# A change to a kernel

A Trainium2 kernel in raw Bass. Each change is traced through the code before it is run; then its result is given, and at the end why.

## The inputs

From the reference program:

~~~python
kernel_name = 'mk_dlrm_tower_d1_rec_r8_5430c8'
~~~

The reference program's inputs, by name, type and shape:

~~~text
dense_ctx: float32 [512, 16]
ids: int32 [512, 39]
tbl_0: float32 [1250, 16]
tbl_1: float32 [1250, 16]
tbl_2: float32 [1000, 16]
tbl_3: float32 [12500, 16]
tbl_4: float32 [125000, 16]
tbl_5: float32 [1250, 16]
tbl_6: float32 [1000, 16]
tbl_7: float32 [12500, 16]
tbl_8: float32 [12500, 16]
tbl_9: float32 [125000, 16]
tbl_10: float32 [125000, 16]
tbl_11: float32 [125000, 16]
tbl_12: float32 [12500, 16]
tbl_13: float32 [125000, 16]
tbl_14: float32 [1250, 16]
tbl_15: float32 [1250, 16]
tbl_16: float32 [1000, 16]
tbl_17: float32 [125000, 16]
tbl_18: float32 [1000, 16]
tbl_19: float32 [1250, 16]
tbl_20: float32 [12500, 16]
tbl_21: float32 [125000, 16]
tbl_22: float32 [1000, 16]
tbl_23: float32 [125000, 16]
tbl_24: float32 [1000, 16]
tbl_25: float32 [12500, 16]
tbl_26: float32 [1000, 16]
tbl_27: float32 [1000, 16]
tbl_28: float32 [12500, 16]
tbl_29: float32 [1250, 16]
tbl_30: float32 [1250, 16]
tbl_31: float32 [125000, 16]
tbl_32: float32 [1000, 16]
tbl_33: float32 [1000, 16]
tbl_34: float32 [1250, 16]
tbl_35: float32 [1250, 16]
tbl_36: float32 [1000, 16]
tbl_37: float32 [1250, 16]
tbl_38: float32 [1250, 16]
W_top1: float32 [400, 512]
b_top1: float32 [512]
W_top2: float32 [512, 256]
b_top2: float32 [256]
W_top3: float32 [256, 1]
L0_rec_W0: float32 [128, 1521]
L0_rec_b0: float32 [128]
L0_rec_W1: float32 [128, 4992]
L0_rec_b1: float32 [128]
L0_rec_W2: float32 [128, 4992]
L0_rec_b2: float32 [128]
~~~

## The kernel

This version passes the check below. Parts that the changes do not touch are left out, as marked.

~~~python
import concourse.bass as bass
from concourse import mybir
from contextlib import ExitStack
import numpy as np
F32 = mybir.dt.float32
F32R = mybir.dt.float32r
I32 = mybir.dt.int32
ALU = mybir.AluOpType
ACT = mybir.ActivationFunctionType
AX = mybir.AxisListType
VOCAB = [1250, 1250, 1000, 12500, 125000, 1250, 1000, 12500, 12500, 125000, 125000, 125000, 12500,
         125000, 1250, 1250, 1000, 125000, 1000, 1250, 12500, 125000, 1000, 125000, 1000, 12500, 1000,
         1000, 12500, 1250, 1250, 125000, 1000, 1000, 1250, 1250, 1000, 1250, 1250]
B, NF, D, H = 512, 39, 16, 128
CTX = 16
T1, T2 = 512, 256
P = 128
TB = P // D
TG = 4
GB = TB * TG
NG = B // GB
NJ = 40
PG = 2
# ... lines 24 to 38 stand in the diff
D_SLOTS, V_SLOTS, G_SLOTS = ([k for k in range(NBK) if KIND[k] == x] for x in "DVG")
assert len(V_SLOTS) == 3 and len(G_SLOTS) == 3 and LAST4 in G_SLOTS[0:2]
N_ACT = len(V_SLOTS) + len(G_SLOTS)
STEPS = [(5, 5), (6, 6), (7, 7), (9, 9), ('V', 9), ('G', 9), ('A', 9), ('F', 9), ('H', 9)]
DONE, n = {}, 0
for what, _ in STEPS:
# ... lines 45 to 96 stand in the diff
            return es.enter_context(nc.sbuf_tensor(name, shape, dt))
        def pb(name):
            return es.enter_context(nc.psum_tensor(name, [P, 512], F32))
        def sem(name):
# ... lines 101 to 114 stand in the diff
        sv = [scaled[:, i, :] for i in range(3)]
        sg = [scaled[:, 3 + i, :] for i in range(3)]
        gsum = [scaled[:, 6 + i, :] for i in range(2)]
        acc = sb("acc", [P, 512])
        acc_b = sb("acc_b", [P, 512])
        x2 = sb("x2", [P, 2, H])
        rows = [sb("rows", [P, QF, D]), sb("rows_second", [P, QF, D])]
# ... lines 122 to 128 stand in the diff
        first_sb = sb("first_sb", [P, QF], I32)
        idx = sb("idx", [P, 2, QF], I32)
        ident = sb("ident", [P, P])
        bmask = sb("bmask", [P, TB])
# ... lines 133 to 163 stand in the diff
        s_gadd = sem("s_gadd")
        s_chain = sem("s_chain")
        s_outer = sem("s_outer")
        s_outer_sb = sem("s_outer_sb")
        s_w2 = sem("s_w2")
# ... lines 169 to 175 left out
        s_h1ps = sem("s_h1ps")
        s_h1 = sem("s_h1")
        s_h2ps = sem("s_h2ps")
        s_h2 = sem("s_h2")
        s_yps = sem("s_yps")
# ... lines 181 to 238 stand in the diff
        @block.sync
        def _(sp):
            sp.dma_start(ids_sb[:, :], ids).then_inc(s_ids, 16)
            sp.dma_start(first_sb[:, :], first_row).then_inc(s_ids, 16)
            sp.dma_start(ident[:, :], ident_in).then_inc(s_const, 16)
            sp.dma_start(bmask[:, :], bmask_in).then_inc(s_const, 16)
            sp.dma_start(bias[:, 0:1], b0).then_inc(s_const, 16)
            sp.dma_start(bias[:, 1:2], b2).then_inc(s_const, 16)
            sp.dma_start(bias[:, 4:8], bt1).then_inc(s_const, 16)
            sp.dma_start(bias[:, 8:10], bt2).then_inc(s_const, 16)
            sp.dma_start(bias[:, 10:12], wt3).then_inc(s_const, 16)
            sp.dma_start(sg[G_SLOTS.index(LAST4)][:, 3 * H:4 * H], b1.broadcast_to((P, H))).then_inc(s_const, 16)
# ... lines 251 to 258 stand in the diff
            sp.dma_start(wt2_sb, wt2).then_inc(s_top, 16)
            sp.dma_start(ctx_sb[:, :], ctx_t).then_inc(s_top, 16)
            sp.wait_ge(s_ysb, 1)
            sp.dma_start(out, acc[0:1, 0:B]).then_inc(s_out, 16)
# ... lines 263 to 280 stand in the diff
                if k < 4:
                    for i in range(4):
# ... lines 283 to 292 stand in the diff
                        last = nc.tensor.transpose(
                            ps[:, t * 2 * HALF1:t * 2 * HALF1 + HALF1 + QF],
# ... lines 295 to 321 stand in the diff
                pe.wait_ge(s_chain, count(g, TG * CHAIN, (t + 1) * CHAIN))
                pe.wait_ge(s_embd, n + 1)
                if not (isinstance(n, int) and n == 0):
                    pe.wait_ge(s_outer_sb, n)
                nc.tensor.matmul(ps_g[:, 0:TB * NJ], x2[:, t % 2, :],
                                 embd[:, :, :].rearrange("p b j -> p (b j)"),
                                 start=True, stop=True).then_inc(s_outer, 1)
# ... lines 329 to 349 stand in the diff
                        pe.wait_ge(s_x1, count(g, 2, 1))
                    if not (first and s < YB):
                        tb, kb = divmod((s - YB) % NS, NBK)
                        gb = g if s >= YB else g - 1
                        if KIND[kb] == "D":
                            pe.wait_ge(s_chain, count(gb, TG * CHAIN, tb * CHAIN + DONE[kb]))
                        else:
                            n = sum(KIND[i] != "D" for i in range(kb + 1))
                            pe.wait_ge(s_scaled, count(gb, TG * N_ACT, tb * N_ACT + n))
                    f, m = fields_of(k)
                    o = y[s % YB][:, 0:m * H]
                    if first and t == 0:
                        pe.wait_ge(s_w1lo, k + 1)
                    hi = x1_hi[:, par, t * P:(t + 1) * P]
                    lo = x1_lo[:, par, t * P:(t + 1) * P]
                    nc.tensor.matmul(o, hi, w_hi[:, f * H:(f + m) * H], start=True, stop=False)
# ... lines 366 to 382 stand in the diff
                body(pair * 2 + 2, 0)
            body(NG - 1, 1, last=True)
            def h1_early(m):
                c = slice(m * P, (m + 1) * P)
                nc.tensor.matmul(h1_ps[m][:, :], wt1_sb[:, 0, c], x_sum0, start=True, stop=False)
# ... lines 388 to 399 stand in the diff
            for m in range(4):
                nc.tensor.matmul(h1_ps[m][:, :], wt1_sb[:, 1, m * P:(m + 1) * P], outer[:, NF, :],
                                 start=False, stop=False)
            def fields3(j, half, start=False, stop=False):
                pe.wait_ge(s_w2lo, j + 3)
# ... lines 405 to 421 left out
            for m in range(2):
                for c in range(4):
                    pe.wait_ge(s_h1, c + 1)
                    last = nc.tensor.matmul(h2_ps[m][:, :], wt2_sb[:, c, m * P:(m + 1) * P], scaled[:, c, :],
                                            start=(c == 0), stop=(c == 3))
                last.then_inc(s_h2ps, 1)
            for c in range(2):
                pe.wait_ge(s_h2, c + 1)
                last = nc.tensor.matmul(ps_g[0:1, :], bias[:, 10 + c:11 + c], scaled[:, 6 + c, :],
                                        start=(c == 0), stop=(c == 1))
# ... lines 432 to 461 stand in the diff
                if y_before is not None:
# ... lines 463 to 470 stand in the diff
                nc.scalar.copy(outer[:, :, bass.ds(n * TB, TB)],
                               ps_g[:, 0:TB * NJ].rearrange("p (b j) -> p j b", b=TB)).then_inc(s_outer_sb, 1)
# ... lines 473 to 492 stand in the diff
                        outer_out(g if t else g - 1, (t - 1) % TG)
# ... lines 494 to 500 stand in the diff
                    if KIND[k] == "V":
                        v = V_SLOTS.index(k)
                        dst = sv[v]
                        if not fresh:
                            after = DONE[D_SLOTS[0]] if v == 0 else DONE["V"]
                            act.wait_ge(s_chain, count(g, TG * CHAIN, (t - 1) * CHAIN + after))
                    else:
                        v = G_SLOTS.index(k)
                        dst = sg[v]
                        if not fresh:
                            act.wait_ge(s_gadd, count(g, TG * 2, (t - 1) * 2 + (1 if v < 2 else 2)))
                    for i in range(m):
                        last_i = nc.scalar.mul(dst[:, i * H:(i + 1) * H], y[s % YB][:, i * H:(i + 1) * H],
                                               embs[:, par, t, f + i:f + i + 1])
# ... lines 515 to 533 stand in the diff
                body(pair * 2 + 1, 1)
                body(pair * 2 + 2, 0)
            act.wait_ge(s_x1, 2 * NG)
            nc.scalar.activation(x_sum0, z0[:, :], ACT.Identity, bias=b0x, scale=1.0).then_inc(s_z, 1)
            body(NG - 1, 1, last=True)
            outer_out(NG - 1, TG - 1)
            def high3(j, half, free=None):
# ... lines 541 to 543 left out
                nc.scalar.copy(w2_hi_flat[:, c], w2_raw[:, bass.ds(j * H, 3 * H)]).then_inc(s_w2hi, 1)
                for i in range(3):
                    nc.scalar.copy(o_hi[3 * half + i],
                                   outer_flat[:, bass.ds((j + i) * B, B)]).then_inc(s_ohi, 1)
            act.wait_ge(s_w2, 16)
            act.wait_ge(s_l0, NCH * NG)
            act.wait_ge(s_outer_sb, NG * TG)
            act.wait_ge(s_y, NS * NG)
# ... lines 552 to 557 left out
            act.wait_ge(s_l2, NF)
            nc.scalar.activation(x_sum2, ps_x1[:, :], ACT.Identity, bias=b2x, scale=1.0).then_inc(s_z, 1)
            for m in range(4):
                act.wait_ge(s_h1ps, m + 1)
                nc.scalar.activation(scaled[:, m, :], h1_ps[m][:, :], ACT.Relu, bias=bias[:, 4 + m:5 + m],
                                     scale=1.0).then_inc(s_h1, 1)
            for m in range(2):
                act.wait_ge(s_h2ps, m + 1)
                nc.scalar.activation(scaled[:, 6 + m, :], h2_ps[m][:, :], ACT.Relu, bias=bias[:, 8 + m:9 + m],
# ... lines 567 to 589 stand in the diff
                                               in1=x1_hi[:, par, :].bitcast(F32), op0=ALU.add,
                                               op1=ALU.subtract).then_inc(s_x1, 1)
                nc.vector.reduce_sum(z0[:, bass.ds(g1 * GB, GB)],
                                     ps_x1[:, :].rearrange("p (b d) -> p b d", d=D),
                                     axis=AX.X).then_inc(s_x1, 1)
            def body(g, par, first=False, last=False):
                for s in range(NS):
                    t, k = divmod(s, NBK)
                    base = t * CHAIN
                    def chained(n):
# ... lines 600 to 612 stand in the diff
                            bank = y[(t * NBK + step) % YB]
                            dve.wait_ge(s_y, count(g, NS, t * NBK + step + 1))
                            start = step == D_SLOTS[0]
                            if start:
                                a = sum(KIND[i] != "D" for i in range(V_SLOTS[0] + 1))
                                dve.wait_ge(s_scaled, count(g, TG * N_ACT, t * N_ACT + a))
                            for i in range(m):
# ... lines 620 to 624 left out
                                nc.vector.scalar_tensor_tensor(
                                    out=acc[:, b], in0=bank[:, b], scalar=embs[:, par, t, f + i:f + i + 1],
                                    in1=sv[0][:, b] if start else acc[:, b],
                                    op0=ALU.mult, op1=ALU.add).then_inc(s_chain, 1)
                        elif step == "V":
                            a = sum(KIND[i] != "D" for i in range(V_SLOTS[2] + 1))
                            dve.wait_ge(s_scaled, count(g, TG * N_ACT, t * N_ACT + a))
                            chained(0)
                            nc.vector.tensor_tensor(acc_b[:, :], sv[1], sv[2], ALU.add).then_inc(s_chain, 1)
                        elif step == "G":
                            dve.wait_ge(s_gadd, count(g, TG * 2, t * 2 + 2))
                            chained(DONE["V"])
                            nc.vector.tensor_tensor(acc_b[:, :], acc_b[:, :], gsum[1],
                                                    ALU.add).then_inc(s_chain, 1)
                        elif step == "A":
                            chained(DONE["G"])
                            nc.vector.tensor_tensor(acc[:, :], acc[:, :], acc_b[:, :],
                                                    ALU.add).then_inc(s_chain, 1)
                        elif step == "F":
                            chained(DONE["A"])
                            nc.vector.tensor_tensor(acc_b[:, 0:256], acc[:, 0:256], acc[:, 256:512],
                                                    ALU.add).then_inc(s_chain, 1)
                        else:
                            chained(DONE["F"])
                            tile_before = count(g, TG, t - 1)
                            if not (isinstance(tile_before, int) and tile_before <= 0):
# ... lines 651 to 661 stand in the diff
                nc.vector.tensor_tensor(w_lo[:, c], w1_raw[:, c], w_hi[:, c].bitcast(F32),
# ... lines 663 to 685 stand in the diff
                body(pair * 2 + 2, 0)
            body(NG - 1, 1, last=True)
            def low3(j, half):
                for i in range(3):
                    dve.wait_ge(s_ohi, j + (i + 1))
                    nc.vector.tensor_tensor(o_lo[3 * half + i], outer_flat[:, bass.ds((j + i) * B, B)],
                                            o_hi[3 * half + i].bitcast(F32), ALU.subtract).then_inc(s_olo, 1)
# ... lines 693 to 697 left out
        def _(pool):
            def row_numbers(at, buffer):
                pool.sem_inc(s_pool_passed)
                nc.gpsimd.tensor_tensor(idx[:, buffer, :], ids_sb[:, bass.ds(at, QF)], first_sb[:, :],
                                        ALU.add).then_inc(s_idx, 2)
            def gather(buffer, i):
# ... lines 704 to 706 left out
                ).then_inc(s_rows[buffer], 16)
            def block_diagonal(g, par, t):
# ... lines 709 to 711 left out
                nc.gpsimd.tensor_tensor(embd[:, :, :],
                                        embs[:, par, t, :].unsqueeze(1).broadcast_to((P, TB, NJ)),
                                        bmask[:, :].unsqueeze(2).broadcast_to((P, TB, NJ)),
                                        ALU.mult).then_inc(s_embd, 1)
            def add(g, t, which, first):
                slot = G_SLOTS[which + 1]
                a = sum(KIND[i] != "D" for i in range(slot + 1))
                pool.wait_ge(s_scaled, count(g, TG * N_ACT, t * N_ACT + a))
                if which == 0:
                    if not (first and t == 0):
                        pool.wait_ge(s_gadd, count(g, TG * 2, t * 2))
                    nc.gpsimd.tensor_tensor(gsum[0], sg[0], sg[1], ALU.add).then_inc(s_gadd, 1)
                else:
                    pool.wait_ge(s_gadd, count(g, TG * 2, t * 2 + 1))
                    if not (first and t == 0):
# ... lines 727 to 733 stand in the diff
                        block_diagonal(g, par, i)
                    elif what == "add":
                        add(g, i // 2, i % 2, first)
                    elif last:
                        continue
# ... lines 739 to 763 stand in the diff
                body(pair * 2 + 1, 1)
                body(pair * 2 + 2, 0)
            body(NG - 1, 1, last=True)
            pool.wait_ge(s_rows[0], 16 * QF * (NIDX // PG - 1) - 16 * (QF - N_EVEN))
            def weights3(j, half, threes):
                c = slice(3 * half * H, 3 * (half + 1) * H)
                pool.wait_ge(s_w2hi, threes)
                pool.sem_inc(s_pool_passed)
                nc.gpsimd.tensor_tensor(w2_lo_flat[:, c], w2_raw[:, bass.ds(j * H, 3 * H)],
                                        w2_hi_flat[:, c].bitcast(F32), ALU.subtract).then_inc(s_w2lo, 3)
# ... lines 774 to 777 left out
def _layout(inputs):
# ... lines 779 to 782 left out
    ids = ids.reshape(NIDX // PG, GB2, 2, QF).transpose(2, 1, 0, 3).reshape(P, NIDX // PG * QF)
    first = np.zeros(NJ, np.int32)
    first[0:NF] = np.cumsum([0] + VOCAB[:-1])
    first_row = np.repeat(first.reshape(2, 1, QF), GB2, axis=1).reshape(P, QF)
# ... lines 787 to 802 stand in the diff
        return w.reshape(H, NF, H).transpose(2, 1, 0).reshape(H, NF * H)
    return [
        ("table", table), ("ids_g", ids), ("first_row", first_row), ("ident_c", ident), ("bmask_c", bmask),
        ("w0a", chunks(w0a, NCH).reshape(P, NCH * H)), ("w0b", chunks(w0b, NCH).reshape(P, NCH * H)),
# ... lines 807 to 814 left out
def kernel(**inputs):
    import concourse.bacc as bacc
    from concourse.bass_utils import run_bass_kernel_spmd
    nc = bacc.Bacc("TRN2", target_bir_lowering=False, num_devices=1)
    arrays, args = {}, []
    for name, a in _layout(inputs):
        a = np.ascontiguousarray(a)
# ... lines 822 to 827 stand in the diff
~~~

## The check

Each version is built for the chip and then run in the instruction-level simulator with its race detector on. The run must end, and the outputs must be finite and agree with the reference within bounds. A version can fail by a data race, a semaphore race, a deadlock, NaN or inf, wrong values, a read of memory that it has not written, or a refusal by the build. The simulator fills memory that was never written with NaN and refuses most reads of bytes that still belong to an earlier tile. The race detector takes semaphore waits and drains, with what follows from them, as order. Queue order serves between TensorE's matmuls and transposes, except in the row-tile case below; on another engine it does not order a compute instruction's write after an earlier compute instruction's read, whatever the distance. It also counts as data races, when nothing orders them, two engines on one PSUM bank and 32-partition quadrant, reads included; two matmuls from different row tiles of one tiling mode into one bank and quadrant; and two Pool instructions in which different Q7 cores both read or both write the same 16 partitions, the cores being counted from each operand's start partition. A wait on an engine's compute instruction covers its earlier compute instructions. Most reads of SBUF or PSUM bytes last written under another tensor's name are refused, padding included.

## Change 1, to the kernel above

~~~diff
--- before.py
+++ after.py
@@ -24,15 +24,15 @@
 GB2 = PG * GB
 QF = NJ // 2
 HALF1 = 32
+NSH = 3
 NCH = 7
-FBLOCKS = [(0, 7), (7, 7), (14, 7), (21, 6), (27, 6), (33, 6)]
-BLOCK_PAIRS = [m * (NF - a) for a, m in FBLOCKS]
-BLOCK_ENDS = [sum(BLOCK_PAIRS[:i + 1]) for i in range(len(FBLOCKS))]
-NPAIR = BLOCK_ENDS[-1]
-assert (NCH - 1) * P < NPAIR <= NCH * P
+PP = NF * NSH
+XROWS = 2 * NF - 20
+XBASE = [17 - NSH * c for c in range(NCH - 1)] + [0]
+SHIFTS = [[19 - base - r for r in range(NSH)] for base in XBASE]
 NBK = 10
 NS = TG * NBK
-YB = 4
+YB = 5
 KIND = "GGVVGDDDVD"
 FIELDS4 = [2, 9, 3, 1, 0, 4, 5, 6, 7, 8]
 LAST4 = FIELDS4.index(9)
@@ -45,52 +45,32 @@
     n += 4 if what in D_SLOTS else 1
     DONE[what] = n
 CHAIN = n
-T_AT = {0: 4, 1: 8, 2: 10, 3: 17, 4: 20, 5: 28, 6: 28}
-M_AT = {0: 8, 1: 15, 2: 18, 3: 22, 4: 27, 5: 33, 6: 33}
-E_AT = {0: 0, 1: 2, 2: 5, 3: 9, 4: 16}
-PE_AT = {(what, i): slot for what, at in (("T", T_AT), ("E", E_AT), ("M", M_AT)) for i, slot in at.items()}
-COPY_AT = 5
-E4_ODD = 0
+E_AT = {4: 7, 0: 10, 1: 12, 2: 15, 3: 18}
+M_AT = {0: 9, 1: 13, 2: 16, 3: 20, 4: 24, 5: 28, 6: 32}
 ACT_LEAD = 1
-DVE_LAG = 1
-X1_ACT, X1_DVE = 33, 35
-N_EVEN = 10
-POOL_BOTH = {("diagonal", t): t * NBK + [8.1, 8.1, 8.1, 8.1][t] for t in range(TG)}
-POOL_BOTH |= {("add", 2 * t + w): t * NBK + [5.5, 7.5][w] for t in range(TG) for w in range(2)}
-GATHER_EVEN = [11, 12, 12, 13, 16, 20, 20, 26, 33, 35]
-GATHER_ODD = [2, 5, 5, 6, 8, 21, 21, 23, 23, 24]
-PAIRS_EVEN, PAIRS_ODD = [22.9, 26, 30, 30], [10, 15, 28, 36.9]
-POOL_AT = [POOL_BOTH | {("gather", i): GATHER_EVEN[i] for i in range(N_EVEN)}
-           | {("pairs", t): PAIRS_EVEN[t] for t in range(TG)},
-           POOL_BOTH | {("gather", N_EVEN + i): GATHER_ODD[i] for i in range(QF - N_EVEN)}
-           | {("pairs", t): PAIRS_ODD[t] for t in range(TG)}]
-def extras(shift=0, kinds="TEM"):
-    at = {}
-    for (what, i), s in sorted(PE_AT.items(), key=lambda x: x[1]):
-        if what in kinds:
-            at.setdefault(max(0, s + shift), []).append((what, i))
-    return at
-def with_extras(shift, kinds):
-    even = extras(shift, kinds)
-    odd = {s: [e for e in es if e[0] != "E"] for s, es in even.items()}
-    if "E" in kinds:
-        odd.setdefault(max(0, E4_ODD + shift), []).insert(0, ("E", 4))
-    return [even, odd]
-PE_EXTRA, ACT_EXTRA, DVE_EXTRA = with_extras(0, "TEM"), with_extras(-ACT_LEAD, "TE"), with_extras(DVE_LAG, "T")
+X1_ACT, X1_DVE = 34, 36
 G_SLOT = 7
 G_ACT = 7
-UNITS = [[e for s in range(NS) for e in extra.get(s, []) if e[0] in "TE"] for extra in PE_EXTRA]
-NU = [len(units) for units in UNITS]
-assert NU[0] % 2 == 0 and NU[1] % 2 == 0
-PRO = [("E", k, 0) for k in range(5)] + [("T", 0, 0), ("T", 1, 0), ("E", 4, 1)]
-PRO += [("T", c, 0) for c in range(2, NCH)]
-PRO_UNITS = [(what, i) for what, i, _ in PRO]
-NPU = len(PRO_UNITS)
+POOL_BOTH = {("diagonal", t): t * NBK + 8.1 for t in range(TG)}
+POOL_BOTH |= {("add", 2 * t + w): t * NBK + [5.5, 7.5][w] for t in range(TG) for w in range(2)}
+POOL_BOTH |= {("product", c): M_AT[c] - 5.1 for c in range(NCH)}
+N_EVEN = 10
+GATHER_EVEN = [19, 20, 22, 23, 26, 30, 31, 34, 37, 39]
+GATHER_ODD = [0, 2, 3, 5, 9, 13, 16, 20, 22, 26]
+POOL_AT = [POOL_BOTH | {("gather", i): GATHER_EVEN[i] for i in range(N_EVEN)},
+           POOL_BOTH | {("gather", N_EVEN + i): GATHER_ODD[i] for i in range(QF - N_EVEN)}]
+EVEN_E = [4, 0, 1, 2, 3]
+ODD_E = [4]
 NIDX = NG + 2 * PG
+def units(par):
+    return EVEN_E if par == 0 else ODD_E
+def pe_extra(s, par):
+    es = [("E", i) for i in units(par) if E_AT[i] == s]
+    return es + [("M", c) for c in range(NCH) if M_AT[c] == s]
 def count(g, per_group, within):
     return g * per_group + within
 def build(nc, table, ids, first_row, ident_in, bmask_in, w0a, w0b, w1, w2, b0, b1, b2,
-          wt1, wt1c, bt1, wt2, bt2, wt3, ctx_t, out):
+          wt1, wt1c, bt1, wt2, bt2, wt3, ctx_t, xt, out):
     es = ExitStack()
     with es:
         def sb(name, shape, dt=F32):
@@ -101,14 +81,12 @@
             return es.enter_context(nc.semaphore(name))
         w_hi = sb("w_hi", [P, NF * H], F32R)
         w_lo = sb("w_lo", [P, NF * H], F32R)
-        w0_hi = sb("w0_hi", [P, NCH, H], F32R)
-        w0_lo = sb("w0_lo", [P, NCH, H], F32R)
+        w0s = sb("w0s", [P, NCH, H])
         outer = sb("outer", [P, NJ, B])
         outer_flat = outer[:, :, :].rearrange("p j b -> p (j b)")
-        pairs = sb("pairs", [P, 2, TG, NPAIR])
-        pairs_flat = pairs[:, :, :, :].rearrange("p a t n -> p (a t n)")
-        pt_hi = sb("pt_hi", [P, 2, 512], F32R)
-        pt_lo = sb("pt_lo", [P, 2, 512], F32R)
+        xa = sb("xa", [P, 2, 512])
+        xb = sb("xb", [P, 2, NCH, 512])
+        xb_flat = xb[:, :, :, :].rearrange("p a c n -> p (a c n)")
         x1_hi = sb("x1_hi", [P, 2, 512], F32R)
         x1_lo = sb("x1_lo", [P, 2, 512], F32R)
         scaled = sb("scaled", [P, 8, 512])
@@ -122,7 +100,6 @@
         emb_t = sb("emb_t", [P, GB2, D])
         emb_t_flat = emb_t[:, :, :].rearrange("p b d -> p (b d)")
         ctx_sb = sb("ctx_sb", [CTX, B])
-        emb = sb("emb", [P, 2, TG, NJ])
         embs = sb("embs", [P, 2, TG, NJ])
         embd = sb("embd", [P, TB, NJ])
         ids_sb = sb("ids_sb", [P, NIDX // PG * QF], I32)
@@ -133,31 +110,27 @@
         z0 = sb("z0", [P, B])
         bias = sb("bias", [P, 16])
         y = [pb(f"y{i}") for i in range(YB)]
-        scr = [pb(f"scr{i}") for i in range(2)]
+        scr = pb("scr")
         ps_x1 = pb("ps_x1")
         ps_g = pb("ps_g")
         s_ids = sem("s_ids")
         s_const = sem("s_const")
         s_w0 = sem("s_w0")
         s_w1 = sem("s_w1")
-        s_w0sum = sem("s_w0sum")
-        s_w0hi = sem("s_w0hi")
-        s_w0lo = sem("s_w0lo")
         s_w1hi = sem("s_w1hi")
         s_w1lo = sem("s_w1lo")
-        s_ones = sem("s_ones")
         s_idx = sem("s_idx")
         s_rows = [sem("s_rows"), sem("s_rows_second")]
         s_zero = sem("s_zero")
         s_unit = sem("s_unit")
         s_unit_act = sem("s_unit_act")
-        s_lo = sem("s_lo")
-        s_pairs = sem("s_pairs")
-        s_block = sem("s_block")
+        s_w0sum = sem("s_w0sum")
+        s_xt = sem("s_xt")
+        s_ab = [[sem(f"s_ab{par}_{c}") for c in range(NCH)] for par in range(2)]
+        s_prod = sem("s_prod")
         s_l0 = sem("s_l0")
         s_x1hi = sem("s_x1hi")
         s_x1 = sem("s_x1")
-        s_embs = sem("s_embs")
         s_embd = sem("s_embd")
         s_y = sem("s_y")
         s_scaled = sem("s_scaled")
@@ -181,58 +154,37 @@
         s_ysb = sem("s_ysb")
         s_out = sem("s_out")
         s_pe_passed = sem("s_pe_passed")
+        s_sp_passed = sem("s_sp_passed")
         s_pool_passed = sem("s_pool_passed")
-        w2_raw = pairs_flat[:, 0:NF * H]
-        wt1_sb = pairs_flat[:, NF * H:NF * H + 3 * T1].rearrange("p (c n) -> p c n", c=3)
-        wt1c_sb = pairs_flat[0:CTX, NF * H + 3 * T1:NF * H + 4 * T1]
+        w2_raw = xb_flat[:, 0:NF * H]
+        wt1_sb = xb_flat[:, NF * H:NF * H + 3 * T1].rearrange("p (c n) -> p c n", c=3)
+        wt1c_sb = xb_flat[0:CTX, NF * H + 3 * T1:NF * H + 4 * T1]
         wt2_sb = emb_t_flat[:, 0:4 * T2].rearrange("p (c n) -> p c n", c=4)
         w1_raw = outer_flat[:, 0:NF * H]
         w0a_raw = outer_flat[:, NF * H:NF * H + NCH * H]
         w0b_raw = outer_flat[:, NF * H + NCH * H:NF * H + 2 * NCH * H]
-        w0s = outer_flat[:, NF * H + 2 * NCH * H:NF * H + 3 * NCH * H]
-        w0_hi_f = w0_hi[:, :, :].rearrange("p c h -> p (c h)")
-        w0_lo_f = w0_lo[:, :, :].rearrange("p c h -> p (c h)")
+        w0s_f = w0s[:, :, :].rearrange("p c h -> p (c h)")
         b0_c, b2_c, b0x, b2x = (bias[:, i:i + 1] for i in range(4))
-        N_PAIRS_ALL = NG * TG
-        def chunk_rows(c):
-            return min(P, NPAIR - c * P)
-        def blocks_of(c):
-            return 1 + sum(end < c * P + chunk_rows(c) for end in BLOCK_ENDS)
         def fields_of(k):
             return FIELDS4[k] * 4, min(4, NF - FIELDS4[k] * 4)
         def columns_of(k):
             f, m = fields_of(k)
             return slice(f * H, (f + m) * H)
         def unit_number(g, par, u):
-            return u if g is None else count(g, sum(NU) // 2, NPU + par * (NU[0] - sum(NU) // 2) + u)
+            return u if g is None else count(g, 3, 5 + 2 * par + u)
         def unit_bank(g, u):
-            return y[u % YB] if g is None else scr[u % 2]
-        def chunk_number(g, c):
-            return c if g is None else count(g, NCH, NCH + c)
-        def seq(g, par):
-            return PRO_UNITS if g is None else UNITS[par]
-        def prev_unit(g, par, u):
-            if g is None:
-                return (None, 0, u - YB) if u >= YB else None
-            if u >= 2:
-                return g, par, u - 2
-            if isinstance(g, int) and g == 0:
-                return None
-            return g - 1, 1 - par, NU[1 - par] - 2 + u
-        def pt_buffers(g, c):
-            if g is None:
-                return [(pt_hi[:, 0, :], pt_lo[:, 0, :]), (pt_hi[:, 1, :], pt_lo[:, 1, :]),
-                        (x1_hi[:, 1, :], x1_lo[:, 1, :])][c % 3]
-            return pt_hi[:, c % 2, :], pt_lo[:, c % 2, :]
-        def chunks_before(units, u):
-            return sum(e[0] == "T" for e in units[:u])
-        w2_hi, w2_lo = w0_hi, w0_lo
-        w2_hi_flat, w2_lo_flat = w0_hi_f, w0_lo_f
+            return y[u] if g is None else scr
+        def embs_ready(g, par):
+            return count(g, 3, 5 - 2 * par)
+        w2_hi = x1_hi[:, :, :].rearrange("p a n -> p (a n)")[:, 0:6 * H].rearrange("p (c h) -> p c h", c=6)
+        w2_lo = x1_lo[:, :, :].rearrange("p a n -> p (a n)")[:, 0:6 * H].rearrange("p (c h) -> p c h", c=6)
+        w2_hi_flat = x1_hi[:, :, :].rearrange("p a n -> p (a n)")
+        w2_lo_flat = x1_lo[:, :, :].rearrange("p a n -> p (a n)")
         o_hi = [w_hi[:, i * B:(i + 1) * B] for i in range(6)]
         o_lo = [w_lo[:, i * B:(i + 1) * B] for i in range(6)]
         x_sum0, x_sum2 = z0[:, :], scaled[:, 5, :]
-        h1_ps = [scr[0], scr[1], y[0], y[1]]
-        h2_ps = [y[2], y[3]]
+        h1_ps = [scr, y[0], y[1], y[2]]
+        h2_ps = [y[3], y[4]]
         def tiles_of(ps):
             return ps[:, 0:TG * 2 * HALF1].rearrange("p (t q f) -> p t q f", t=TG, q=2)[:, :, :, 0:QF]
         block = es.enter_context(nc.Block())
@@ -251,8 +203,48 @@
             sp.dma_start(w0a_raw, w0a).then_inc(s_w0, 16)
             sp.dma_start(w0b_raw, w0b).then_inc(s_w0, 16)
             sp.dma_start(w1_raw, w1).then_inc(s_w1, 16)
-            sp.wait_ge(s_pairs, N_PAIRS_ALL)
-            sp.wait_ge(s_unit, unit_number(NG - 1, 1, 0))
+            def spread():
+                q0 = emb_t[0:QF, :, :].rearrange("p b d -> p (b d)")
+                q1 = emb_t[HALF1:HALF1 + QF, :, :].rearrange("p b d -> p (b d)")
+                sp.dma_start(xt[19:39, :], q0).then_inc(s_xt, 16)
+                sp.dma_start(xt[39:59, :], q1).then_inc(s_xt, 16)
+                sp.dma_start(xt[0:16, :], q1[0:16, :]).then_inc(s_xt, 16)
+                sp.dma_start(xt[16:19, :], q1[16:19, :]).then_inc(s_xt, 16)
+            def fetch(par):
+                def rows_at(base, step):
+                    return bass.AP(xt.tensor, base * GB2 * D + par * 512,
+                                   [[GB2 * D, NF], [step * GB2 * D, NSH], [1, 512]])
+                sp.dma_start(xa[0:PP, par, :].rearrange("(j r) n -> j r n", r=NSH),
+                             rows_at(19, 0)).then_inc(s_ab[par][0], 16)
+                for c in range(NCH):
+                    sp.dma_start(xb[0:PP, par, c, :].rearrange("(j r) n -> j r n", r=NSH),
+                                 rows_at(XBASE[c], 1)).then_inc(s_ab[par][c], 16)
+            sp.wait_ge(s_unit_act, 4)
+            spread()
+            sp.wait_ge(s_xt, 64)
+            fetch(0)
+            fetch(1)
+            def even(g):
+                sp.wait_ge(s_unit_act, unit_number(g, 0, 5))
+                for c in range(NCH):
+                    sp.wait_ge(s_ab[1][c], count(g, 16, 32) if c == 0 else count(g, 8, 16))
+                sp.sem_inc(s_sp_passed)
+                spread()
+                sp.wait_ge(s_xt, count(g, 32, 128))
+                sp.wait_ge(s_l0, count(g, NCH, NCH))
+                sp.sem_inc(s_sp_passed)
+                fetch(0)
+            def odd(g):
+                sp.wait_ge(s_l0, count(g, NCH, NCH))
+                sp.sem_inc(s_sp_passed)
+                fetch(1)
+            even(0)
+            with sp.Fori(0, NG // 2 - 1) as pair:
+                odd(pair * 2 + 1)
+                even(pair * 2 + 2)
+            for c in range(NCH):
+                sp.wait_ge(s_ab[0][c], (NG // 2 + 1) * (32 if c == 0 else 16))
+            sp.wait_ge(s_l0, NCH * NG)
             sp.dma_start(w2_raw, w2).then_inc(s_w2, 16)
             sp.dma_start(wt1_sb, wt1).then_inc(s_top, 16)
             sp.dma_start(wt1c_sb, wt1c).then_inc(s_top, 16)
@@ -263,18 +255,9 @@
             sp.wait_ge(s_out, 16)
         @block.tensor
         def _(pe):
-            def free_unit(g, par, u):
-                before = prev_unit(g, par, u)
-                if before is None:
-                    return
-                bg, bpar, bu = before
-                units = seq(bg, bpar)
-                if units[bu][0] == "T":
-                    pe.wait_ge(s_lo, chunk_number(bg, chunks_before(units, bu)) + 1)
-                else:
-                    pe.wait_ge(s_unit_act, unit_number(bg, bpar, bu) + 1)
             def step_e(g, par, u, k, half, from_rows, rows_wait):
-                free_unit(g, par, u)
+                if g is not None:
+                    pe.wait_ge(s_unit_act, unit_number(g, par, u))
                 ps = unit_bank(g, u)
                 if k == 0:
                     pe.wait_ge(*rows_wait)
@@ -283,10 +266,9 @@
                         last = nc.tensor.transpose(ps[0:QF, i * P:(i + 1) * P], from_rows[:, :, 4 * k + i],
                                                    ident[:, :])
                 else:
-                    if half == 0:
-                        back = next(n for n in range(1, u + 1) if seq(g, par)[u - n] == ("E", 3))
-                        pe.wait_ge(s_unit_act, unit_number(g, par, u - back) + 1)
-                    if g is not None:
+                    if g is None:
+                        pe.wait_ge(s_unit_act, 4)
+                    else:
                         pe.sem_inc(s_pe_passed)
                     for t in range(TG):
                         b = half * GB + t * TB
@@ -295,27 +277,11 @@
                             emb_t[0:HALF1 + QF, b:b + TB, :].rearrange("p b d -> p (b d)"),
                             ident[0:HALF1 + QF, 0:HALF1 + QF])
                 last.then_inc(s_unit, 1)
-            def step_t(g, gpar, u, c, par, pairs_wait):
-                free_unit(g, gpar, u)
-                ps = unit_bank(g, u)
-                if g is None:
-                    pe.wait_ge(s_block, blocks_of(c))
-                elif c == 0:
-                    pe.wait_ge(s_pairs, pairs_wait)
-                n = chunk_rows(c)
-                for t in range(TG):
-                    last = nc.tensor.transpose(ps[0:n, t * P:(t + 1) * P], pairs[:, par, t, c * P:c * P + n],
-                                               ident[:, :])
-                last.then_inc(s_unit, 1)
-            def step_m(g, c, x1_free):
-                pe.wait_ge(s_lo, chunk_number(g, c) + 1)
+            def step_m(g1, par1, c, x1_free):
+                pe.wait_ge(s_prod, count(g1, NCH, c + 1))
                 if c == 0 and x1_free is not None:
                     pe.wait_ge(s_x1, x1_free)
-                n = chunk_rows(c)
-                hi, lo = pt_buffers(g, c)
-                nc.tensor.matmul(ps_x1[:, :], w0_hi[0:n, c, :], hi[0:n, :], start=(c == 0), stop=False)
-                nc.tensor.matmul(ps_x1[:, :], w0_lo[0:n, c, :], hi[0:n, :], start=False, stop=False)
-                nc.tensor.matmul(ps_x1[:, :], w0_hi[0:n, c, :], lo[0:n, :], start=False,
+                nc.tensor.matmul(ps_x1[:, :], w0s[0:PP, c, :], xb[0:PP, par1, c, :], start=(c == 0),
                                  stop=(c == NCH - 1)).then_inc(s_l0, 1)
             def outer_products(g, t):
                 n = count(g, TG, t)
@@ -329,21 +295,15 @@
             def body(g, par, first=False, last=False):
                 for s in range(NS):
                     t, k = divmod(s, NBK)
-                    extra = PE_EXTRA[par].get(s, [])
-                    if first and s <= YB:
-                        extra = [e for n in range(YB + 1) for e in PE_EXTRA[par].get(n, [])] if s == YB else []
-                    for what, i in extra:
-                        u = UNITS[par].index((what, i)) if what != "M" else None
+                    for what, i in pe_extra(s, par):
                         if last:
                             continue
-                        if what == "T":
-                            step_t(g, par, u, i, 1 - par, count(g, TG, TG))
-                        elif what == "E":
-                            step_e(g, par, u, i, par, rows[1 if first else 0],
+                        if what == "E":
+                            step_e(g, par, units(par).index(i), i, 1 - par, rows[1 if first else 0],
                                    (s_rows[1], 16 * QF) if first else
                                    (s_rows[0], count(g, 16 * QF // PG, 16 * QF)))
                         else:
-                            step_m(g, i, count(g, 2, 2))
+                            step_m(count(g, 1, 1), 1 - par, i, count(g, 2, 2))
                     if k == G_SLOT and (t or not first):
                         outer_products(g if t else g - 1, (t - 1) % TG)
                     if s == 0:
@@ -366,17 +326,11 @@
                     nc.tensor.matmul(o, hi, w_lo[:, f * H:(f + m) * H], start=False, stop=False)
                     nc.tensor.matmul(o, lo, w_hi[:, f * H:(f + m) * H], start=False, stop=True).then_inc(s_y, 1)
             pe.wait_ge(s_const, 8 * 16)
-            for u, (what, i, n) in enumerate(PRO):
-                if what == "E":
-                    step_e(None, 0, u, i, n, rows[0], (s_rows[0], 16 * QF))
-                else:
-                    if i == 0:
-                        pe.wait_ge(s_w0lo, 1)
-                    step_t(None, 0, u, i, 0, None)
-                    if i >= 2:
-                        step_m(None, i - 2, None)
-            step_m(None, NCH - 2, None)
-            step_m(None, NCH - 1, None)
+            for k in range(5):
+                step_e(None, 0, k, k, 0, rows[0], (s_rows[0], 16 * QF))
+            pe.wait_ge(s_w0sum, 1)
+            for c in range(NCH):
+                step_m(0, 0, c, None)
             body(0, 0, first=True)
             with pe.Fori(0, NG // 2 - 1) as pair:
                 body(pair * 2 + 1, 1)
@@ -388,12 +342,11 @@
                 nc.tensor.matmul(h1_ps[m][:, :], wt1c_sb[:, c], ctx_sb[:, :], start=False, stop=False)
             pe.wait_ge(s_top, 4 * 16)
             pe.wait_ge(s_z, 1)
-            pe.wait_ge(s_lo, NCH * NG)
             pe.wait_ge(s_unit_act, unit_number(NG - 1, 1, 0))
             h1_early(0)
-            h1_early(1)
             outer_products(NG - 1, TG - 1)
             pe.wait_ge(s_scaled, NG * TG * N_ACT)
+            h1_early(1)
             h1_early(2)
             h1_early(3)
             pe.wait_ge(s_outer_sb, NG * TG)
@@ -432,30 +385,26 @@
             last.then_inc(s_yps, 1)
         @block.scalar
         def _(act):
-            def unit(g, gpar, u, what, i, par):
+            def unit(g, gpar, u, i, par):
                 act.wait_ge(s_unit, unit_number(g, gpar, u) + 1)
                 ps = unit_bank(g, u)
-                if what == "T":
-                    n = chunk_number(g, i)
-                    if g is None:
-                        if i >= 3:
-                            act.wait_ge(s_l0, i - 2)
-                    else:
-                        act.wait_ge(s_l0, n - (1 if i >= 2 else i))
-                    r = chunk_rows(i)
-                    nc.scalar.copy(pt_buffers(g, i)[0][0:r, :], ps[0:r, :]).then_inc(s_unit_act, 1)
-                elif i < 4:
-                    if g is None and i == 0:
-                        act.wait_ge(s_zero, 1)
-                    for q in range(2):
+                if i < 4:
+                    if i == 0:
+                        if g is None:
+                            act.wait_ge(s_zero, 1)
+                        else:
+                            act.wait_ge(s_xt, count(g, 32, 64))
+                    for q, n in ((0, QF), (1, QF - 1)):
                         last = nc.scalar.copy(
-                            emb_t[q * HALF1:q * HALF1 + QF, :, 4 * i:4 * i + 4].rearrange("p b d -> p d b"),
-                            ps[0:QF, :].rearrange("p (d q b) -> p q d b", d=4, q=2)[:, q])
+                            emb_t[q * HALF1:q * HALF1 + n, :, 4 * i:4 * i + 4].rearrange("p b d -> p d b"),
+                            ps[0:n, :].rearrange("p (d q b) -> p q d b", d=4, q=2)[:, q])
                     last.then_inc(s_unit_act, 1)
                 else:
-                    if g is not None:
-                        act.wait_ge(s_embs, count(g, 1, 1))
-                    nc.scalar.copy(emb[:, par, :, :].rearrange("p t (q f) -> p t q f", q=2),
+                    if not (g is None or isinstance(g, int) and g == 0):
+                        act.wait_ge(s_embd, count(g, TG, 0))
+                        act.wait_ge(s_scaled, count(g, TG * N_ACT, 0))
+                        act.wait_ge(s_chain, count(g, TG * CHAIN, DONE["A"] - CHAIN))
+                    nc.scalar.copy(embs[:, par, :, :].rearrange("p t (q f) -> p t q f", q=2),
                                    tiles_of(ps)).then_inc(s_unit_act, 1)
             def x1_high(g, par, chunks, y_before):
                 act.wait_ge(s_l0, chunks)
@@ -463,8 +412,6 @@
                     act.wait_ge(s_y, y_before)
                 nc.scalar.activation(x1_hi[:, par, :], ps_x1[:, :], ACT.Identity, bias=b0_c,
                                      scale=1.0).then_inc(s_x1hi, 1)
-            def copy_embs(par):
-                nc.scalar.copy(embs[:, par, :, 0:NF], emb[:, par, :, 0:NF]).then_inc(s_embs, 1)
             def outer_out(g, t):
                 n = count(g, TG, t)
                 act.wait_ge(s_outer, n + 1)
@@ -473,20 +420,9 @@
             def body(g, par, first=False, last=False):
                 for s in range(NS):
                     t, k = divmod(s, NBK)
-                    extra = ACT_EXTRA[par].get(s, [])
-                    if first and s <= 1:
-                        extra = [e for n in range(2) for e in ACT_EXTRA[par].get(n, [])] if s else []
-                    if s == COPY_AT and not last:
-                        if first:
-                            act.wait_ge(s_unit_act, PRO.index(("E", 4, 1)) + 1)
-                        else:
-                            act.wait_ge(s_embd, count(g, TG, 0))
-                            act.wait_ge(s_scaled, count(g, TG * N_ACT, 0))
-                            act.wait_ge(s_chain, count(g, TG * CHAIN, DONE["A"] - CHAIN))
-                        copy_embs(1 - par)
-                    for what, i in extra:
-                        if not last:
-                            unit(g, par, UNITS[par].index((what, i)), what, i, par)
+                    for i in units(par):
+                        if E_AT[i] - ACT_LEAD == s and not last:
+                            unit(g, par, units(par).index(i), i, 1 - par)
                     if s == X1_ACT and not last:
                         x1_high(g, 1 - par, count(g, NCH, 2 * NCH), count(g, NS, 0) if not first else None)
                     if k == G_ACT and (t or not first):
@@ -494,7 +430,7 @@
                     if KIND[k] == "D":
                         continue
                     if s == 0:
-                        act.wait_ge(s_embs, count(g, 1, 1))
+                        act.wait_ge(s_unit_act, embs_ready(g, par))
                     act.wait_ge(s_y, count(g, NS, s + 1))
                     f, m = fields_of(k)
                     fresh = first and t == 0
@@ -515,19 +451,14 @@
                     last_i.then_inc(s_scaled, 1)
             act.wait_ge(s_const, 8 * 16)
             nc.scalar.mul(bias[:, 2:4], bias[:, 0:2], float(D))
-            act.wait_ge(s_w0sum, 1)
-            nc.scalar.copy(w0_hi_f, w0s).then_inc(s_w0hi, 1)
             def weights_high(n):
                 act.wait_ge(s_w1, 16)
                 c = columns_of(n)
                 nc.scalar.copy(w_hi[:, c], w1_raw[:, c]).then_inc(s_w1hi, 1)
             for n in range(NBK):
                 weights_high(n)
-            for u, (what, i, n) in enumerate(PRO):
-                unit(None, 0, u, what, i, n)
-                if (what, i, n) == ("E", 4, 0):
-                    act.wait_ge(s_unit_act, u + 1)
-                    copy_embs(0)
+            for k in range(5):
+                unit(None, 0, k, k, 0)
             x1_high(None, 0, NCH, None)
             body(0, 0, first=True)
             with act.Fori(0, NG // 2 - 1) as pair:
@@ -567,23 +498,10 @@
                                      scale=1.0).then_inc(s_h2, 1)
             act.wait_ge(s_yps, 1)
             nc.scalar.copy(acc[0:1, 0:B], ps_g[0:1, :]).then_inc(s_ysb, 1)
-        def tile_pairs(eng, par, t, blocks=range(len(FBLOCKS))):
-            for i in blocks:
-                (a, m), at = FBLOCKS[i], BLOCK_ENDS[i] - BLOCK_PAIRS[i]
-                n = NF - a
-                last = eng.tensor_tensor(
-                    pairs[:, par, t, at:at + m * n].rearrange("p (j k) -> p j k", j=m),
-                    emb[:, par, t, a:a + m].unsqueeze(2).broadcast_to((P, m, n)),
-                    emb[:, par, t, a:NF].unsqueeze(1).broadcast_to((P, m, n)), ALU.mult)
-            return last
+        def product(eng, par, c):
+            return eng.tensor_tensor(xb[0:PP, par, c, :], xb[0:PP, par, c, :], xa[0:PP, par, :], ALU.mult)
         @block.vector
         def _(dve):
-            def chunk_low(g, par, c, u):
-                dve.wait_ge(s_unit_act, unit_number(g, par, u) + 1)
-                r = chunk_rows(c)
-                hi, lo = pt_buffers(g, c)
-                nc.vector.tensor_tensor(lo[0:r, :], unit_bank(g, u)[0:r, :], hi[0:r, :].bitcast(F32),
-                                        ALU.subtract).then_inc(s_lo, 1)
             def x1_low(g1, par):
                 dve.wait_ge(s_x1hi, count(g1, 1, 1))
                 nc.vector.scalar_tensor_tensor(out=x1_lo[:, par, :], in0=ps_x1[:, :], scalar=b0_c,
@@ -600,13 +518,10 @@
                         v = count(g, TG * CHAIN, base + n)
                         if not (isinstance(v, int) and v <= 0):
                             dve.wait_ge(s_chain, v)
-                    for what, i in DVE_EXTRA[par].get(s, []):
-                        if not last:
-                            chunk_low(g, par, i, UNITS[par].index((what, i)))
                     if s == X1_DVE and not last:
                         x1_low(g + 1, 1 - par)
                     if s == 0:
-                        dve.wait_ge(s_embs, count(g, 1, 1))
+                        dve.wait_ge(s_unit_act, embs_ready(g, par))
                     for step in [w for w, at in STEPS if at == k]:
                         if step in D_SLOTS:
                             f, m = fields_of(step)
@@ -651,11 +566,10 @@
                                 dve.wait_ge(s_outer, tile_before)
                             nc.vector.tensor_tensor(x2[:, t % 2, :], acc_b[:, 0:H], acc_b[:, H:2 * H],
                                                     ALU.add).then_inc(s_chain, 1)
-            nc.vector.memset(emb_t[:, :, :], 0.0).then_inc(s_zero, 1)
+            nc.vector.memset(emb_t[0:HALF1, :, :], 0.0)
+            nc.vector.memset(emb_t[HALF1:2 * HALF1, :, :], 1.0).then_inc(s_zero, 1)
             dve.wait_ge(s_w0, 32)
-            nc.vector.tensor_tensor(w0s, w0a_raw, w0b_raw, ALU.add).then_inc(s_w0sum, 1)
-            dve.wait_ge(s_w0hi, 1)
-            nc.vector.tensor_tensor(w0_lo_f, w0s, w0_hi_f.bitcast(F32), ALU.subtract).then_inc(s_w0lo, 1)
+            nc.vector.tensor_tensor(w0s_f, w0a_raw, w0b_raw, ALU.add).then_inc(s_w0sum, 1)
             def weights_low(n):
                 dve.wait_ge(s_w1hi, n + 1)
                 c = columns_of(n)
@@ -663,23 +577,10 @@
                                         ALU.subtract).then_inc(s_w1lo, 1)
             for n in range(NBK):
                 weights_low(n)
-            dve.wait_ge(s_unit_act, PRO.index(("E", 4, 0)) + 1)
-            c = 0
-            for i in range(len(FBLOCKS)):
-                while c < NCH and blocks_of(c) < i:
-                    chunk_low(None, 0, c, PRO.index(("T", c, 0)))
-                    c += 1
-                for t in range(TG):
-                    last = tile_pairs(nc.vector, 0, t, [i])
-                last.then_inc(s_block, 1)
-            for c in range(c, NCH - 1):
-                chunk_low(None, 0, c, PRO.index(("T", c, 0)))
-            dve.wait_ge(s_unit_act, PRO.index(("E", 4, 1)) + 1)
-            tile_pairs(nc.vector, 1, 0).then_inc(s_pairs, 1)
-            chunk_low(None, 0, NCH - 1, PRO.index(("T", NCH - 1, 0)))
+            for c in range(NCH):
+                dve.wait_ge(s_ab[0][c], 32 if c == 0 else 16)
+                product(nc.vector, 0, c).then_inc(s_prod, 1)
             x1_low(0, 0)
-            for t in range(1, TG):
-                tile_pairs(nc.vector, 1, t).then_inc(s_pairs, 1)
             body(0, 0, first=True)
             with dve.Fori(0, NG // 2 - 1) as pair:
                 body(pair * 2 + 1, 1)
@@ -727,7 +628,7 @@
                         pool.wait_ge(s_chain, count(g, TG * CHAIN, (t - 1) * CHAIN + DONE["G"]))
                     nc.gpsimd.tensor_tensor(gsum[1], gsum[0], sg[2], ALU.add).then_inc(s_gadd, 1)
             def body(g, par, first=False, last=False):
-                pool.wait_ge(s_embs, count(g, 1, 1))
+                pool.wait_ge(s_unit_act, embs_ready(g, par))
                 pool.sem_inc(s_pool_passed)
                 for (what, i), _ in sorted(POOL_AT[par].items(), key=lambda x: x[1]):
                     if what == "diagonal":
@@ -739,25 +640,22 @@
                     elif what == "gather":
                         if i == 0:
                             if not first:
-                                pool.wait_ge(s_unit, unit_number(g, par, UNITS[par].index(("E", 3))) + 1)
+                                pool.wait_ge(s_unit, unit_number(g, par, units(par).index(3)) + 1)
                             row_numbers(count(g, QF // PG, 2 * QF), 0)
                             pool.wait_ge(s_idx, count(g, 1, 6))
                             pool.sem_inc(s_pool_passed)
                         gather(0, i)
                     else:
-                        if i == 0:
-                            pool.wait_ge(s_unit_act, unit_number(g, par, UNITS[par].index(("E", 4))) + 1)
-                            pool.wait_ge(s_unit, NPU if first else
-                                         unit_number(g - 1, 1 - par, UNITS[1 - par].index(("T", NCH - 1))) + 1)
-                        tile_pairs(nc.gpsimd, par, i).then_inc(s_pairs, 1)
-            nc.gpsimd.memset(embs[:, :, :, NF:NJ], 1.0).then_inc(s_ones, 1)
+                        pool.wait_ge(s_ab[1 - par][i], count(g, 16, 32) if i == 0 and par == 0 else
+                                     count(g, 16, 48) if i == 0 else
+                                     count(g, 8, 16) if par == 0 else count(g, 8, 24))
+                        product(nc.gpsimd, 1 - par, i).then_inc(s_prod, 1)
             pool.wait_ge(s_ids, 32)
             for buffer in range(2):
                 row_numbers(buffer * QF, buffer)
                 pool.wait_ge(s_idx, 2 * (buffer + 1))
                 for i in range(QF):
                     gather(buffer, i)
-            pool.wait_ge(s_ones, 1)
             pool.wait_ge(s_const, 8 * 16)
             body(0, 0, first=True)
             with pool.Fori(0, NG // 2 - 1) as pair:
@@ -787,16 +685,21 @@
     ident = np.eye(P, dtype=np.float32)
     bmask = np.repeat(np.eye(TB, dtype=np.float32), D, axis=0)
     w0 = a["L0_rec_W0"].reshape(H, NF, NF)
-    w0a = np.zeros((NCH * P, H), w0.dtype)
-    w0b = np.zeros((NCH * P, H), w0.dtype)
-    at = 0
-    for f, m in FBLOCKS:
-        n = NF - f
-        w0a[at:at + m * n] = w0[:, f:f + m, f:].reshape(H, m * n).T
-        other = w0[:, f:, f:f + m].transpose(2, 1, 0).copy()
-        other[:, 0:m] = 0
-        w0b[at:at + m * n] = other.reshape(m * n, H)
-        at += m * n
+    w0a = np.zeros((NCH, P, H), w0.dtype)
+    w0b = np.zeros((NCH, P, H), w0.dtype)
+    done = set()
+    for c in range(NCH):
+        for r, shift in enumerate(SHIFTS[c]):
+            if shift in done:
+                continue
+            done.add(shift)
+            for j in range(NF):
+                k = (j - shift) % NF
+                w0a[c, NSH * j + r] = w0[:, j, k]
+                if shift:
+                    w0b[c, NSH * j + r] = w0[:, k, j]
+    assert done == set(range(NF // 2 + 1))
+    w0a, w0b = w0a.reshape(NCH * P, H), w0b.reshape(NCH * P, H)
     def chunks(x, n):
         return x.reshape(n, P, -1).transpose(1, 0, 2)
     def by_field(w):
@@ -822,6 +725,7 @@
         arrays[f"in_{name}"] = a
         args.append(nc.dram_tensor(f"in_{name}", a.shape, mybir.dt.from_np(a.dtype), kind="ExternalInput").ap())
     res = nc.dram_tensor("out_0", (1, B), F32, kind="ExternalOutput").ap()
-    build(nc, *args, res)
+    xt = nc.dram_tensor("xt", (XROWS + 1, GB2 * D), F32).ap()
+    build(nc, *args, xt, res)
     r = run_bass_kernel_spmd(nc, [arrays], core_ids=[0])
     return r.results[0]["out_0"].reshape(B, 1)
~~~

### Trace

1. Hunks in order.
- Constants: NSH=3, PP=117, XBASE/SHIFTS, YB 4→5, new E_AT/M_AT, and Pool lists with "product" entries.
- Buffers: `xa`, `xb`, `w0s` replace `pairs`, `pt_*`, `w0_hi/lo` and `emb`. PSUM loses one scr bank and gains y4.
- Semaphores: `s_xt`, `s_ab[2][7]` and `s_prod` arrive; `s_lo`, `s_pairs`, `s_block` and `s_embs` go.
- Tail aliases: w2_hi/lo move to x1_hi/x1_lo, and w2_raw and wt1 move to xb.
- SP: `spread`, `fetch`, `even`, `odd`.
- PE: units are E only, and step_m is one fp32 matmul.
- ACT writes embs directly from E4.
- DVE: two memsets and seven prologue products.
- Pool: products in the bodies.
- Host: w0a/w0b layout. DRAM scratch `xt` is [59,1024].

2. Space. PSUM: 5 y + scr + ps_x1 + ps_g = 8 banks. SBUF removed: 3584 + 28416 + 8192 + 1280 bytes. Added: 4096 + 28672. The net is 8704 bytes less. The tail use of xb is 4992 + 4·512 = 7040 elements, of 7168. Space is fine.

3. Layout of xt. Rows 19..38 hold fields 0..19, rows 39..58 hold 20..39, and rows 0..18 hold 20..38, so row r is field (r−19) mod 39. Chunk 0 has base 17 and shifts 2,1,0. Chunk 6 has base 0 and shifts 19,18,17; 17 is already done, so its weights are zero. The highest row read is 17+38+2 = 57. Shifts 0..19 name each unordered pair once, and w0a and w0b carry both orders. The values agree.

4. Does the fetch destination address legally? `xb[0:PP, par, c, :].rearrange("(j r) n -> j r n", r=NSH)` has dim 0 stepping three partitions and dim 1 stepping one. The Trainium skill's DMA page warns that an SBUF-side pattern whose later dim steps whole partitions builds and runs, but lands inside the partition of dim 0 on the chip. The source cannot merge for xa, whose step is 0. Whether the simulator models the chip's reading is not shown. The doubt stays open as a secondary risk.

5. emb_t and the ones column. The memset puts 1.0 in rows 32..63, ACT writes rows 32..50 (`QF - 1`), and row 51 stays 1.0. E4 transposes rows 0..51, and rows 20..31 are zero. Embs column 39 becomes 1.0, which replaces the Pool memset. Rows 64 and up are not read before wt2 lands. Closed by `act.wait_ge(s_zero, 1)`, since a wait on the later memset covers the earlier one.

6. Unit numbers: 3g+5+2par+u. Group 0 has 5..9, group 1 has 10, group 2 starts at 11, and the end is 52. `embs_ready`: g=0 is 5, g=1 is 6, g=2 is 11; each is one past that group's E4. E4's overwrite of embs waits for s_embd, s_scaled and s_chain of group g−1. These hold.

7. SP loop. even(0) waits s_unit_act 10, s_ab[1][0]≥32 and the others ≥16, then spreads and waits s_xt 128. For g=2: unit 16, s_ab[1][0]≥64, s_xt 192. Is the earlier fetch(0) finished reading xt? The E units of body g come on PE after the matmuls of group g, which waited on products, which waited on s_ab[0]. Ordered. ACT's rewrite of emb_t waits s_xt 64+32g, after the preceding spread. fetch(0) in even(g) waits s_l0 7g+7, which is group g's matmuls, so xb[0] and xa[0] are free. odd(g) is alike. Last: even(14) waits 52 units, the exact total. fetch(0) runs 9 times, matching `(NG // 2 + 1)`. The s_l0 total is 7+15·7 = 112 = NCH·NG. No deadlock shows.

8. Tail. h1_early(0) uses scr after unit 52. h1_early(1) uses y0, last read by DVE at k=5 of the last tile; the preceding `outer_products` waits for the whole chain, so it is free, and y1 and y2 are too. ACT waits s_y = NS·NG before high3 writes w2_hi over x1_hi. Fine.

9. Who increments s_prod? In the prologue, DVE: `product(nc.vector, 0, c).then_inc(s_prod, 1)`, seven times. In the bodies, Pool: `product(nc.gpsimd, 1 - par, i).then_inc(s_prod, 1)`. PE waits `count(g1, NCH, c + 1)`, which is 1..7 in the prologue. Can Pool's first increment come before DVE's seventh?

10. Pool's order in body(0): product 0 sits at M_AT[0]−5.1 = 3.9, the first entry. The first add is at 5.5, product 1 at 7.9, the first diagonal at 8.1, gathers from 19. Before product 0, Pool waits only for its prologue's s_ids, s_idx and s_const, then `embs_ready(0,0)` = 5, then `s_ab[1][0]` ≥ 32. E4 of the prologue depends on rows and the zeroing, not on products. fetch(1) follows fetch(0) on SP with no wait between. Nothing ties Pool's product 0 to DVE's products 0..6.

11. By hand: DVE has finished six products (s_prod=6). Pool finishes xb[1, chunk 0], so s_prod=7. PE's wait for 7 passes, and the matmul on `xb[0:PP, 0, 6, :]` runs while DVE has not written it. The same holds at values 1..6. DVE is also held behind ten `weights_low` steps, which leaves Pool more room. The wait can be met by either engine's increment, and neither is ordered with the other.

12. Later groups: Pool's product 1 comes after add 0, which needs s_scaled from body(0). ACT reaches that only after `x1_high(None, 0, NCH, None)`, that is s_l0 ≥ 7. So only product 0 escapes. In later bodies Pool alone increments s_prod. The removed `s_unit` ≥ NPU wait, and slot 22.9 for the old first pairs entry, had kept Pool's increments behind the prologue.

13. Weighing. The certain structural fault is s_prod, raised by unordered DVE and Pool increments beneath PE's prologue waits. It is a semaphore race, with a data race on xb behind it. The partition-stepping DMA destination is the rival, and would show as an unwritten read or a refusal if modelled. The forecast is a semaphore race on s_prod.

Verdict before the run: it fails with a semaphore race (chance of passing: 12 in 100).

### Result

The version was refused by the build.

~~~text
AssertionError: Cannot rearrange SBTensorHandle or PSumTensorHandle across different partitions
  line 729, in kernel: build(nc, *args, xt, res)
  line 191, in build: @block.sync
  line 225, in _: fetch(0)
  line 217, in fetch: sp.dma_start(xa[0:PP, par, :].rearrange("(j r) n -> j r n", r=NSH),
~~~

## Trying a fix

Step 4 found the pattern, leaving the refusal open. `fetch` splits the partitions of `xa` with `(j r)`; `xb` repeats it. Contiguous blocks of NF rows per shift need no split, but the host order and `s_ab` counts must follow. Step 11's `s_prod` race is mended too.

~~~diff
--- before.py
+++ after.py
@@ -212,12 +212,12 @@
                 sp.dma_start(xt[16:19, :], q1[16:19, :]).then_inc(s_xt, 16)
             def fetch(par):
-                def rows_at(base, step):
-                    return bass.AP(xt.tensor, base * GB2 * D + par * 512,
-                                   [[GB2 * D, NF], [step * GB2 * D, NSH], [1, 512]])
-                sp.dma_start(xa[0:PP, par, :].rearrange("(j r) n -> j r n", r=NSH),
-                             rows_at(19, 0)).then_inc(s_ab[par][0], 16)
+                cols = slice(par * 512, (par + 1) * 512)
+                for r in range(NSH):
+                    sp.dma_start(xa[r * NF:(r + 1) * NF, par, :],
+                                 xt[19:19 + NF, cols]).then_inc(s_ab[par][0], 16)
                 for c in range(NCH):
-                    sp.dma_start(xb[0:PP, par, c, :].rearrange("(j r) n -> j r n", r=NSH),
-                                 rows_at(XBASE[c], 1)).then_inc(s_ab[par][c], 16)
+                    for r in range(NSH):
+                        sp.dma_start(xb[r * NF:(r + 1) * NF, par, c, :],
+                                     xt[XBASE[c] + r:XBASE[c] + r + NF, cols]).then_inc(s_ab[par][c], 16)
             sp.wait_ge(s_unit_act, 4)
             spread()
@@ -228,5 +228,5 @@
                 sp.wait_ge(s_unit_act, unit_number(g, 0, 5))
                 for c in range(NCH):
-                    sp.wait_ge(s_ab[1][c], count(g, 16, 32) if c == 0 else count(g, 8, 16))
+                    sp.wait_ge(s_ab[1][c], count(g, 48, 96) if c == 0 else count(g, 24, 48))
                 sp.sem_inc(s_sp_passed)
                 spread()
@@ -244,5 +244,5 @@
                 even(pair * 2 + 2)
             for c in range(NCH):
-                sp.wait_ge(s_ab[0][c], (NG // 2 + 1) * (32 if c == 0 else 16))
+                sp.wait_ge(s_ab[0][c], (NG // 2 + 1) * (96 if c == 0 else 48))
             sp.wait_ge(s_l0, NCH * NG)
             sp.dma_start(w2_raw, w2).then_inc(s_w2, 16)
@@ -579,5 +579,5 @@
                 weights_low(n)
             for c in range(NCH):
-                dve.wait_ge(s_ab[0][c], 32 if c == 0 else 16)
+                dve.wait_ge(s_ab[0][c], 96 if c == 0 else 48)
                 product(nc.vector, 0, c).then_inc(s_prod, 1)
             x1_low(0, 0)
@@ -647,7 +647,9 @@
                         gather(0, i)
                     else:
-                        pool.wait_ge(s_ab[1 - par][i], count(g, 16, 32) if i == 0 and par == 0 else
-                                     count(g, 16, 48) if i == 0 else
-                                     count(g, 8, 16) if par == 0 else count(g, 8, 24))
+                        if first and i == 0:
+                            pool.wait_ge(s_prod, NCH)
+                        pool.wait_ge(s_ab[1 - par][i], count(g, 48, 96) if i == 0 and par == 0 else
+                                     count(g, 48, 144) if i == 0 else
+                                     count(g, 24, 48) if par == 0 else count(g, 24, 72))
                         product(nc.gpsimd, 1 - par, i).then_inc(s_prod, 1)
             pool.wait_ge(s_ids, 32)
@@ -696,7 +698,7 @@
             for j in range(NF):
                 k = (j - shift) % NF
-                w0a[c, NSH * j + r] = w0[:, j, k]
+                w0a[c, NF * r + j] = w0[:, j, k]
                 if shift:
-                    w0b[c, NSH * j + r] = w0[:, k, j]
+                    w0b[c, NF * r + j] = w0[:, k, j]
     assert done == set(range(NF // 2 + 1))
     w0a, w0b = w0a.reshape(NCH * P, H), w0b.reshape(NCH * P, H)
~~~

Each DMA now has 39 consecutive partitions on one side and 39 consecutive DRAM rows on the other, so nothing splits partitions. Three DMAs per chunk triple every `s_ab` count: 96 for chunk 0, 48 for the others. Pool's first product waits for the seven prologue products, none of which depends on it, so no cycle arises. The main risk is a later fault that the early refusal hid, since nothing after `fetch` has yet been built. Chance of passing: 62 in 100.

The patched version passed the check.

The run confirms that the split was the fault the build met; the patched version was not run on a chip. The patch cures it, at 24 DMAs per `fetch` instead of 8. Chunk 0 has six DMAs on its semaphore, not "Three DMAs per chunk". The `s_prod` wait, not tested alone, gives up overlap between Pool's first product and DVE's seven; placing product 0 after add 0 would by step 12's reasoning order it too, but that was not run.

## Why change 1 failed

The builder lets a `rearrange` split the free dims of an SBTensorHandle or PSumTensorHandle, but not its partition dim. The rule is the message's; the Trainium skill's DMA and SBUF pages give a likely ground for it, that partitions come from dim 0 alone. Before the change the printed views kept `p` whole, as in `"p (j k) -> p j k"`.

The second fault, which the trace foresaw, rests on another rule: for PE's prologue waits on `s_prod`, where every increment is 1, an increment that a wait did not count is safe only when it is ordered after the wait or after the increments the wait counted. Pool's first increment of `s_prod` was ordered after neither.

On a chip. The build refuses this version, so no program exists and nothing reaches a chip.

The trace in hindsight. Step 4 went wrong. It quoted the deciding operand, "has dim 0 stepping three partitions and dim 1 stepping one", then kept it as "a secondary risk" and asked mainly whether the simulator models the chip's reading. It took the page's "builds and runs" as covering this library's `rearrange`, although the printed `(j r)` splits the partition dim of an SBUF tensor. Step 13 did name a refusal as possible, but ranked a race above a fault met while SP's code is being built, which precedes any run.

Steps 9 to 11 found a second fault, two engines raising `s_prod` under PE's waits 1..7. The build stopped before it could show, and the patched version orders Pool's first product after DVE's seven, so no run shows it; it rests on the printed code alone.

Step 3's formula does not hold for row 58, which holds field 39, the ones; no fetch reads that row.

To carry over. When a change adds a `rearrange` that splits the partition dim of an SBUF or PSUM tensor in raw Bass (an SBTensorHandle or PSumTensorHandle), treat it as refused by the build and rank it ahead of any race; for a DMA, do the blocking with separate DMAs or in the DRAM access pattern.
